# Cross-attention over a context, causal self-attention and a gated feed-forward stage

A Trainium2 kernel in raw Bass, and a series of changes to it. Each change is traced through the code, then its result is given.

The kernel projects 64 context chunks into keys and values and runs 64 cross-attention heads; a second attention and a gated stage follow. In the head loop the PE issues 16 score steps per head, with the row maxima of later heads and the projections of later chunks placed between them. ACT takes exponentials and copies out key and value chunks, the DVE reduces maxima and forms key remainders, Pool clips and copies value heads, and SP moves key parts through DRAM. The PSUM bank `kps` alternates in heads 0 to 43 between a key chunk (`i + KLEAD`) and a value chunk (`i + VLEAD`). Counting semaphores order everything: `k_ps`, `k_1` and `k_r` for keys, `v_ps` and `v_out` for values, `max_ps` and `max_red` for maxima.

## The inputs

The reference program's inputs, by name, type and shape:

~~~text
x: float32 [4, 256, 256]
ctx_768: float32 [4, 4096, 192]
L0_xattn_Wq: float32 [256, 256]
L0_xattn_bq: float32 [256]
L0_xattn_Wk: float32 [192, 256]
L0_xattn_bk: float32 [256]
L0_xattn_Wv: float32 [192, 256]
L0_xattn_bv: float32 [256]
L0_xattn_Wo: float32 [256, 256]
L0_xattn_bo: float32 [256]
L0_attn_Wk: float32 [256, 256]
L0_attn_Wq: float32 [256, 256]
L0_attn_Wv: float32 [256, 256]
L0_attn_Wo: float32 [256, 256]
L0_attn_bo: float32 [256]
L0_attn_kln_g: float32 [16]
L0_attn_kln_b: float32 [16]
L0_attn_qln_g: float32 [16]
L0_attn_qln_b: float32 [16]
L0_ffn_slot_init: float32 [64, 256]
L0_ffn_w1: float32 [512, 128]
L0_ffn_b1: float32 [128]
L0_ffn_w2: float32 [128, 64]
L0_ffn_b2: float32 [64]
L0_ffn_tau: float32 [1]
L0_ffn_Wih: float32 [768, 256]
L0_ffn_Whh: float32 [768, 256]
L0_ffn_bih: float32 [768]
L0_ffn_bhh: float32 [768]
L0_ffn_wq: float32 [256, 64]
L0_ffn_bq: float32 [64]
L0_ffn_wk: float32 [256, 64]
L0_ffn_bk: float32 [64]
L0_ffn_wv: float32 [256, 256]
L0_ffn_bv: float32 [256]
L0_ffn_ln_g: float32 [256]
L0_ffn_ln_b: float32 [256]
L0_ffn_wvp: float32 [256, 256]
L0_ffn_bvp: float32 [256]
L0_ffn_wo: float32 [256, 256]
L0_ffn_bo: float32 [256]
~~~

## The kernel

This version passes the check below. Parts that the changes do not touch are left out, as marked.

~~~python
from contextlib import ExitStack
import concourse.bass as bass
from concourse import mybir
ALU = mybir.AluOpType
ACT = mybir.ActivationFunctionType
F32 = mybir.dt.float32
BF16 = mybir.dt.bfloat16
I32 = mybir.dt.int32
AX = mybir.AxisListType
P = 128
B, T, D = 4, 256, 256
S, C = 4096, 192
H = 16
DH = D // H
NT = B * T // P
QT = T // P
NH = B * H
C2 = C - P
CH = 256
NCH = B * S // CH
KLEAD, VLEAD = 20, 17
ST = 16
LEAD = 4
CLIP = 10000.0
EPS = 1e-5
SL = 64
FH = 128
QS = D // 4
NEAR = 9800.0
def build(nc, a, out):
    with ExitStack() as ctx:
        def sb(name, shape, dt=F32):
            return ctx.enter_context(nc.sbuf_tensor(name, shape, dt))
        banks = ctx.enter_context(ExitStack())
        def psum(name, n=1):
            shape = [P, 512] if n == 1 else [P, n, 512]
            return banks.enter_context(nc.psum_tensor(name, shape, F32))
        def sem(name):
            return ctx.enter_context(nc.semaphore(name))
# ... lines 40 to 42 left out
        misc = psum("misc")
        kps = psum("kps")
        banks.close()
        setA, setB = psum("setA", 4), psum("setB", 4)
# ... lines 47 to 170 left out
        kscr = nc.dram_tensor("kscr", [D, 3, B * S], BF16, kind="Internal").ap()
        qscr1 = nc.dram_tensor("qscr1", [D, 3, B * T], BF16, kind="Internal").ap()
        qscr2 = nc.dram_tensor("qscr2", [D, B * T], BF16, kind="Internal").ap()
        qscr3 = nc.dram_tensor("qscr3", [D, B * T], BF16, kind="Internal").ap()
# ... lines 175 to 185 left out
        stacks_in = [sem(f"stacks_in{n}") for n in range(4)]
        vh_ready = sem("vh_ready")
        max_ps, max_red = sem("max_ps"), sem("max_red")
        m_row, m_clip, m_1, m_res, m_2, m_3 = (sem(f"m_{n}") for n in ("row", "clip", "1", "res", "2", "3"))
# ... lines 190 to 201 left out
        kqT_ps, kT_out, qT_out = sem("kqT_ps"), sem("kT_out"), sem("qT_out")
        v2_zero, a_ps, a_max, a_part, sel_set, shT_ps, shT_out, a_exp, p_used, o2_rc, o2_out = (
            sem(f"a_{n}") for n in ("zero", "ps", "max", "part", "sel", "shT_ps", "shT_out", "exp", "p_used",
                                    "o_recip", "o_out"))
        sm_out, cv_ps, cv_out, tau_out = (sem(n) for n in ("sm_out", "cv_ps", "cv_out", "tau_out"))
# ... lines 207 to 223 left out
        def wait(eng, s, value):
            if not (isinstance(value, int) and value <= 0):
                eng.wait_ge(s, value)
        def wait_alone(eng, s, value):
            wait(eng, s, value)
            if not isinstance(value, int):
                eng.sem_inc(passed[eng], 1)
        @block.sync
        def _(sp):
            def load_ctx(slot, c):
                src = a["ctxT"][bass.ds(c, 1), :, :].rearrange("o c t -> (o c) t")
                sp.dma_start(ctx4[:, slot, 0, :], src[0:P, :]).then_inc(ctx_in[slot], 16)
                sp.dma_start(ctx4[0:C2, slot, 1, :], src[P:C, :]).then_inc(ctx_in[slot], 16)
# ... lines 237 to 254 left out
            def write_k(par, c):
                wait_alone(sp, k_3, c + 1)
                for g in range(2):
                    sp.dma_start(kscr[g * P:(g + 1) * P, :, bass.ds(c * CH, CH)],
                                 kparts[:, par, g, :, :]).then_inc(kscr_w[par], 16)
            def load_stacks(b, h, slot):
                done = stacks_in[slot]
                rows, cols = bass.ds(h * DH, DH), bass.ds(b * S, S)
                sp.dma_start(kst[0:48, slot, :], kscr[rows, :, cols].rearrange("d r t -> (d r) t")).then_inc(done, 16)
                for n, r in enumerate((0, 1, 0)):
                    sp.dma_start(kst[48 + 16 * n:64 + 16 * n, slot, :],
                                 kscr[rows, r:r + 1, cols].rearrange("d r t -> (d r) t")).then_inc(done, 16)
                cols = bass.ds(b * T, T)
                sp.dma_start(qst[0:48, slot, :], qscr1[rows, :, cols].rearrange("d r t -> (d r) t")).then_inc(done, 16)
                for n, scr in enumerate((qscr2, qscr2, qscr3)):
                    sp.dma_start(qst[48 + 16 * n:64 + 16 * n, slot, :], scr[rows, cols]).then_inc(done, 16)
            def early_job(c, slot):
                wait_alone(sp, v_ps, c + 1)
                load_ctx(slot, c + 4)
                write_k(slot % 2, c)
# ... lines 275 to 300 left out
            sp.wait_ge(k_ps, 19)
            load_ctx(2, VLEAD + 1)
            write_k(0, 18)
            sp.wait_ge(k_ps, 20)
            load_ctx(3, VLEAD)
            write_k(1, 19)
            load_stacks(0, 2, 2)
            def head(it, u, k_job, v_job, k_load, v_load, ahead):
                i = it * 4 + u
                if ahead:
                    j = i + 3
                    wait_alone(sp, st_ps, ST * i)
                    wait_alone(sp, kscr_w[0], 32 * (it * 2 + 10 + u // 2) if k_job else 16 * NCH)
                    wait_alone(sp, kscr_w[1], 32 * (it * 2 + 9 + u % 2 + u // 2) if k_job else 16 * NCH)
                    load_stacks(j // H, j % H, (u + 3) % 4)
                if k_job:
                    wait_alone(sp, k_ps, i + KLEAD + 1)
                    if k_load:
                        load_ctx(u % 2, i + KLEAD + 2)
                    write_k(u % 2, i + KLEAD)
                if v_load:
                    wait_alone(sp, v_ps, i + VLEAD + 1)
                    load_ctx(2 + (u + 1) % 2, i + VLEAD + 2)
            for u in range(4):
                head(0, u, True, True, True, True, True)
            for name, row in bias.items():
                sp.dma_start(row, a[name].rearrange("(o n) -> o n", o=1)).then_inc(rows_in, 16)
# ... lines 328 to 337 left out
            with sp.Fori(1, 10, 1) as it:
                for u in range(4):
                    head(it, u, True, True, True, True, True)
            for u in range(4):
                head(10, u, True, True, u < 2, True, True)
            for u in range(4):
                head(11, u, False, u < 3, False, u < 1, True)
            for u in range(4):
                head(12, u, False, False, False, False, True)
            sp.wait_ge(vh_ready, 3 * H + 1)
            for name, dst in wt.items():
                sp.dma_start(dst, a[name].rearrange("(c p) n -> p c n", p=P)).then_inc(late_in, 16)
            with sp.Fori(13, 15, 1) as it:
                for u in range(4):
                    head(it, u, False, False, False, False, True)
            head(15, 0, False, False, False, False, True)
            for n in range(4):
                sp.wait_ge(x_new, 8 + n + 1)
# ... lines 356 to 358 left out
        def _(pool):
# ... lines 360 to 392 left out
            def k_second(c, par):
                wait_alone(pool, k_r, c + 1)
                pool.tensor_copy(kparts[:, par, :, 1, :], kres[:, par, :, :]).then_inc(k_2, 1)
            def k_third(c, par):
                wait_alone(pool, k_2, c + 1)
                pool.tensor_tensor(kparts[:, par, :, 2, :], kres[:, par, :, :], kparts[:, par, :, 1, :],
                                   ALU.subtract).then_inc(k_3, 1)
            def add_bias(k):
                pool.wait_ge(ln_xn, NT * (k + 1))
                for n in range(4):
                    xs = x_sb[:, 2 * n:2 * n + 2, :]
                    pool.tensor_tensor(xs, xs, bo[:, k, :].unsqueeze(1).to_broadcast([P, 2, D]),
                                       ALU.add).then_inc(x_bias, 1)
            def copy_vh(slot, half, h, i):
                pool.tensor_copy(vh[:, slot, :, 0:DH],
                                 v_sb[:, bass.ds(half * 32, 32), bass.ds(h * DH, DH)]).then_inc(vh_ready, 1)
            with pool.Fori(0, KLEAD // 2, 1) as n:
                k_third(2 * n, 0)
                k_third(2 * n + 1, 1)
            pool.wait_ge(bo_in, 32)
            add_bias(0)
            pool.wait_ge(v_out, VLEAD)
            pool.wait_ge(rest_set, 16)
            copy_vh(0, 0, 0, 0)
            def head(it, u, k_job, v_job, ahead):
                i = it * 4 + u
                wait_alone(pool, flag_set, i + 1)
                clipping = pool.value_load(flag[96:97, 0:1])
                with pool.If(clipping != 0):
                    with pool.Fori(0, ST // 8, 1) as half:
                        for s in range(8):
                            n = i * ST + half * 8 + s
                            p = prob[:, s, :].rearrange("p (n q) -> p n q", n=2)
                            bound = low[:, :].unsqueeze(1).to_broadcast([P, 2, T])
                            wait_alone(pool, exp_done, n + 1)
                            pool.tensor_scalar(p, p, 1.0, None, ALU.min).then_inc(clip_step, 1)
                            wait_alone(pool, low_set, i + 1)
                            wait_alone(pool, clip_step, 3 * n + 1)
                            pool.tensor_tensor(p, p, bound, ALU.subtract).then_inc(clip_step, 1)
                            wait_alone(pool, clip_step, 3 * n + 2)
                            pool.tensor_scalar(p, p, 0.0, None, ALU.max).then_inc(clip_step, 1)
                            wait_alone(pool, clip_step, 3 * n + 3)
                            pool.tensor_tensor(p, p, bound, ALU.add).then_inc(clip_done, 1)
                with pool.Else():
                    pool.sem_inc(clip_step, 3 * ST)
                    pool.sem_inc(clip_done, ST)
                if ahead:
                    wait_alone(pool, v_out, i + VLEAD if v_job else NCH)
                    wait_alone(pool, pv_done, 8 * i)
                    copy_vh((u + 1) % 2, ((i + 1) // H) % 2, (i + 1) % H, i + 1)
                if k_job:
                    k_second(i + KLEAD, u % 2)
                    k_third(i + KLEAD, u % 2)
            for u in range(4):
                head(0, u, True, True, True)
            with pool.Fori(1, 11, 1) as it:
                for u in range(4):
                    head(it, u, True, True, True)
            for u in range(4):
                head(11, u, False, True, True)
            with pool.Fori(12, 15, 1) as it:
                for u in range(4):
                    head(it, u, False, False, True)
            for u in range(4):
                head(15, u, False, False, u < 3)
            pool.wait_ge(vh_ready, NH)
            pool.memset(v2e, 0.0).then_inc(v2_zero, 1)
            pool.wait_ge(pv_done, 8 * NH)
# ... lines 461 to 470 left out
        def _(act):
            def norm_sd(k):
                act.wait_ge(ln_ag, NT * (k + 1))
                act.activation(rstd[:, :, 0], mv[:, :, 1], ACT.Sqrt, bias=epsc[:, :]).then_inc(ln_sq, 1)
            def turned(k):
                for n in range(2):
                    act.wait_ge(xnT_ps, 4 * k + n + 1)
                    act.activation(xnT[:, 0, n * 512:(n + 1) * 512], st[n][:, :], ACT.Copy).then_inc(xnT_act, 1)
            def k_first(c, par, before):
                wait(act, k_ps, c + 1)
                wait(act, kscr_w[par], 32 * before)
                act.activation(kparts[:, par, :, 0, :], kps[:, :].rearrange("p (g t) -> p g t", g=2),
                               ACT.Copy).then_inc(k_1, 1)
            def v_copy(bank, c):
                wait(act, v_ps, c + 1)
                act.activation(v_sb[:, bass.ds((c * 2) % 64, 2), :].rearrange("p n d -> p (n d)"),
                               bank[:, :], ACT.Copy).then_inc(v_out, 1)
            k_first(0, 0, 0)
            v_copy(mxb[1], 0)
            act.wait_ge(consts, 11)
            norm_sd(0)
            k_first(1, 1, 0)
            v_copy(mxb[1], 1)
            turned(0)
            act.wait_ge(q_full, 4)
            act.activation(q1, q_sb, ACT.Copy).then_inc(q_1, 1)
            for c in range(2, 4):
                k_first(c, c % 2, c // 2)
                v_copy(mxb[1], c)
            with act.Fori(1, 4, 1) as n:
                for u in range(4):
                    k_first(n * 4 + u, u % 2, n * 2 + u // 2)
                    v_copy(mxb[1], n * 4 + u)
            k_first(16, 0, 8)
            act.wait_ge(qscr_w, 160)
            v_copy(mxb[1], 16)
            for c in range(17, KLEAD):
                k_first(c, c % 2, c // 2)
            def head(it, u, k_job, v_job):
                i = it * 4 + u
                for s in range(ST):
                    wait(act, st_ps, i * ST + s + 1)
                    if s % 2 == 0:
                        wait(act, pv_done, i * 8 + s // 2 - 3)
                    act.activation(prob[:, s % 8, :], st[bank_of[s]][:, :], ACT.Exp).then_inc(exp_done, 1)
                    if s == 1:
                        wait(act, low_ps, i + 1)
                        wait(act, clip_done, ST * i)
                        act.activation(low[:, :], misc[:, 0:T], ACT.Exp, bias=negclip[:, :]).then_inc(low_set, 1)
                    if s == 5 and k_job:
                        k_first(i + KLEAD, u % 2, it * 2 + u // 2 + KLEAD // 2)
                    if s == 13 and v_job:
                        wait(act, vh_ready, i + 1)
                        v_copy(kps, i + VLEAD)
            for u in range(4):
                head(0, u, True, True)
            with act.Fori(1, 11, 1) as it:
                for u in range(4):
                    head(it, u, True, True)
            for u in range(4):
                head(11, u, False, u < 3)
            with act.Fori(12, 16, 1) as it:
                for u in range(4):
                    head(it, u, False, False)
            act.wait_ge(head_out, NH)
            turned(1)
            norm_sd(1)
            turned(2)
            for t in range(NT):
                act.wait_ge(kq_c, t + 1)
                if t >= 4:
                    act.wait_ge(kq_var, t - 3)
                act.activation(sq[:, t % 4, :, :], kqc[:, t, :, :], ACT.Square).then_inc(kq_sq, 1)
                if t % 2:
                    n = t // 2
                    act.wait_ge(v2_ps, n + 1)
                    act.wait_ge(v2_zero, 2)
                    for e, v2 in enumerate((v2e, v2o)):
                        act.activation(
                            v2[:, 2 * n:2 * n + 2, :].rearrange("p t (h e d) -> p t h e d", e=2, d=DH)[:, :, :, e, :],
                            (mxb[1], acc, misc, kps)[n][:, :].rearrange(
                                "p (t h e d) -> p t h e d", t=2, e=2, d=DH)[:, :, :, e, :],
                            ACT.Copy).then_inc(v2_out, 1)
                if t in (4, 7):
                    half = slice(4 * (t // 7), 4 * (t // 7) + 4)
                    act.wait_ge(kq_var, half.stop)
                    act.activation(hsd[:, half, :], hvar[:, half, :], ACT.Sqrt, bias=epsc[:, :],
                                   scale=1.0 / DH).then_inc(kq_sd, 1)
            act.wait_ge(gb_out, 1)
            for m in range(4):
                act.wait_ge(kqT_ps, 2 * m + 2)
                for e in range(2):
                    act.activation((qeT, qoT)[e][:, :, m * T:(m + 1) * T],
                                   (st[2], mxb[0])[m % 2][:, :].rearrange("p (g t) -> p g t", g=2), ACT.Identity,
                                   bias=gbp[:, 1 + e, 1:2], scale=gbp[:, 1 + e, 0:1]).then_inc(qT_out, 1)
            act.wait_ge(sel_set, 1)
            def shift_turned(b):
                at = (setB[:, 0:2, 3 * P:4 * P], setA[:, 2:4, 3 * P:4 * P])[b // 3]
                act.wait_ge(a_max, 8 * b + 14) if b < 3 else act.wait_ge(shT_ps, 1)
                act.activation(shT[:, b * T:(b + 1) * T].rearrange("p (n q) -> p n q", n=2), at,
                               ACT.Copy).then_inc(shT_out, 1)
            for b in range(3):
                shift_turned(b)
            for n in range(16):
                act.wait_ge(a_ps, 16 + n + 1)
                if n >= 2:
                    act.wait_ge(p_used, n - 1)
                act.activation(pexp[:, n % 2, :, :], setB[:, :, 0:3 * P], ACT.Exp).then_inc(a_exp, 1)
                if n == 0:
                    shift_turned(3)
            norm_sd(2)
            turned(3)
            act.wait_ge(cv_out, 1)
            for n in range(2):
                act.wait_ge(h_ps, n + 1)
                act.activation(hT[:, n * 512:(n + 1) * 512], (mxb[1], acc)[n][:, :], ACT.Gelu,
                               bias=cvec[:, :]).then_inc(h_out, 1)
            act.wait_ge(l_sub, 1)
            act.activation(lexp, lsub, ACT.Exp).then_inc(l_exp, 1)
            for r in range(2):
                act.wait_ge(g_ps, r + 1)
                act.activation(rz[:, r, :], (mxb[0], misc)[r][:, :], ACT.Sigmoid).then_inc(g_rz, 1)
            for r in range(2):
                act.wait_ge(g_sum, r + 1)
                act.activation(cand[:, r, :], snew[:, r, :], ACT.Tanh).then_inc(g_n, 1)
            for n in range(2):
                act.wait_ge(alT_ps, n + 1)
                act.activation(alphaT[:, 4 * n:4 * n + 4, :].rearrange("p t q -> p (t q)"),
                               (acc, st[0])[n][0:SL, :], ACT.Copy).then_inc(alT_out, 1)
            for n in range(2):
                act.wait_ge(v4_ps, n + 1)
                act.activation(v4[:, 2 * n:2 * n + 2, :].rearrange("p b d -> p (b d)"),
                               (mxb[1], acc)[n][0:SL, :], ACT.Copy).then_inc(v4_out, 1)
            act.wait_ge(c_sub, 1)
            act.activation(att, att, ACT.Exp).then_inc(c_exp, 1)
            act.wait_ge(y_ag, 2)
            act.activation(rstd[:, 0:2, 0], mv[:, 0:2, 1], ACT.Sqrt, bias=epsc[:, :]).then_inc(y_sd, 1)
# ... lines 608 to 612 left out
        def _(dve):
# ... lines 614 to 618 left out
            def k_rest(c, par):
                wait(dve, k_1, c + 1)
                wait(dve, k_3, c - 1)
                dve.tensor_tensor(kres[:, par, :, :], kps[:, :].rearrange("p (g t) -> p g t", g=2),
                                  kparts[:, par, :, 0, :], ALU.subtract).then_inc(k_r, 1)
            def norm(k):
                for j in range(NT):
                    if k > 0 and j % 2 == 0:
                        dve.wait_ge(x_new, 4 * (k - 1) + j // 2 + 1)
                    dve.bn_stats(stats[:, j, :], x_sb[:, j, :]).then_inc(ln_st, 1)
# ... lines 629 to 637 left out
            def turned(k):
                for n in range(2):
                    dve.wait_ge(xnT_ps, 4 * k + n + 3)
                    dve.tensor_copy(xnT[:, 1, n * 512:(n + 1) * 512], (st[2], mxb[0])[n][:, :]).then_inc(xnT_dve, 1)
            def early_rest(c, par):
                k_rest(c, par)
                wait(dve, k_r, c + 1)
                dve.tensor_copy(kparts[:, par, :, 1, :], kres[:, par, :, :]).then_inc(k_2, 1)
# ... lines 646 to 668 left out
            def reduce_step(j, par, s):
                if s == 0:
                    wait(dve, m_row, j - 1)
                wait(dve, max_ps, j * ST + s + 1)
                dve.reduce_max(mxp[:, par, s // 8, s % 8:s % 8 + 1], mxb[s % 2][:, :], AX.X).then_inc(max_red, 1)
# ... lines 674 to 701 left out
            SHIFT_AT = {LEAD + n: n for n in range(6)} | {12: 6, 13: 7}
            def max_step(it, u, s, near, far):
                i = it * 4 + u
                if s < LEAD and near:
                    reduce_step(i + 1, (u + 1) % 2, s + ST - LEAD)
                elif s >= LEAD and far:
                    reduce_step(i + 2, u % 2, s - LEAD)
                if SHIFT_AT.get(s) is not None and near:
                    shift_step(i + 1, (u + 1) % 4, SHIFT_AT[s])
            for s in range(ST - LEAD):
                reduce_step(0, 0, s)
            early_rest(18, 0)
            for s in range(ST):
                max_step(-1, 3, s, True, True)
                if s == 3:
                    early_rest(19, 1)
            def take_sums(i):
                wait(dve, fin_ps, i + 1)
                dve.reciprocal(rcp[:, :], done[:, :, DH]).then_inc(fin_rcp, 1)
            def normalise(i):
                wait(dve, fin_rcp, i + 1)
                dve.tensor_tensor(o_sb[:, bass.ds(i // H, 1), :, bass.ds(i % H * DH, DH)]
                                  .rearrange("p o q d -> p (o q) d"), done[:, :, 0:DH],
                                  rcp[:, :].unsqueeze(2).to_broadcast([P, QT, DH]), ALU.mult).then_inc(head_out, 1)
            done = misc[:, 0:64].rearrange("p (q d) -> p q d", q=2)
            def save_acc(i):
                wait(dve, pv_done, 8 * (i + 1))
                wait(dve, fin_ps, i)
                dve.tensor_copy(accs[:, :], acc[:, 0:T]).then_inc(acc_out, 1)
            def head(it, u, k_job, near, far):
                i = it * 4 + u
                first = isinstance(it, int) and i == 0
                wait(dve, flag_abs, i + 1)
                wait(dve, clip_done, ST * i)
                dve.tensor_scalar(flag[96:97, :], flagf[96:97, :], NEAR, None, ALU.is_gt).then_inc(flag_set, 1)
                for s in range(ST):
                    max_step(it, u, s, near, far)
                    if s == 2 and not first:
                        save_acc(i - 1)
                    if s == 6 and k_job:
                        k_rest(i + KLEAD, u % 2)
                    if s == 7 and not first:
                        take_sums(i - 1)
                    if s == 8 and not first:
                        normalise(i - 1)
            for u in range(4):
                head(0, u, True, True, True)
            with dve.Fori(1, 11, 1) as it:
                for u in range(4):
                    head(it, u, True, True, True)
            with dve.Fori(11, 15, 1) as it:
                for u in range(4):
                    head(it, u, False, True, True)
            for u in range(4):
                head(15, u, False, u < 3, u < 2)
            save_acc(NH - 1)
            take_sums(NH - 1)
            normalise(NH - 1)
            def add_out(k, banks):
                for n in range(4):
                    dve.wait_ge(out_ps, 4 * k + n + 1)
                    if k < 2:
                        dve.wait_ge(x_bias, 4 * k + n + 1)
                    xs = x_sb[:, 2 * n:2 * n + 2, :].rearrange("p t d -> p (t d)")
                    dve.tensor_tensor(xs, xs, banks[n][:, :], ALU.add).then_inc(x_new, 1)
            four = (mxb[1], acc, misc, kps)
            turned(1)
            add_out(0, four)
            norm(1)
            dve.wait_ge(gb_ps, 1)
            dve.tensor_scalar(gbp[:, :, :].rearrange("p n k -> p (n k)"), misc[:, 0:6], D ** -0.25, None,
                              ALU.mult).then_inc(gb_out, 1)
            turned(2)
            ring = (st[0], st[1], st[2], mxb[0])
            def kq_variance(t):
                dve.wait_ge(kq_sq, t + 1)
                dve.reduce_sum(hvar[:, t, :], sq[:, t % 4, :, :], AX.X).then_inc(kq_var, 1)
            def kq_recip(half):
                dve.wait_ge(kq_sd, half + 1)
                dve.reciprocal(hrs[:, 4 * half:4 * half + 4, :], hsd[:, 4 * half:4 * half + 4, :]).then_inc(kq_rs, 1)
            def kq_scale(t):
                dve.wait_ge(kq_rs, t // 4 + 1)
                dve.tensor_tensor(kqc[:, t, :, :], kqc[:, t, :, :],
                                  hrs[:, t, :].unsqueeze(2).to_broadcast([P, 2 * H, DH]), ALU.mult).then_inc(kq_n, 1)
# ... lines 786 to 808 left out
            def a_maxima(n):
                b, r = n // 4, n % 4
                bank = (setB, setA)[n % 2]
                dve.wait_ge(a_ps, n + 1)
                for qt in range(QT):
                    dve.tensor_reduce(amax[:, 2 * b + qt, :, r], bank[:, :, qt * P:(2 * qt + 1) * P], AX.X, ALU.max,
                                      negate=True).then_inc(a_max, 1)
            def a_shift(b):
                tok = slice(2 * b, 2 * b + 2)
# ... lines 818 to 820 left out
                if b == 0:
                    dve.wait_ge(sel_set, 1)
                dve.wait_ge(a_max, 8 * (b + 1))
                dve.tensor_copy(part[0], full).then_inc(a_part, 1)
                dve.wait_ge(a_part, 4 * b + 1)
# ... lines 826 to 830 left out
            def a_norm(u):
                bank, inv = setA[:, u % 2, :], arcp[u % 2]
                dve.wait_ge(p_used, 2 * u + 2)
                if u >= 2:
                    dve.wait_ge(o2_out, u - 1)
                dve.reciprocal(inv[:, :], bank[:, T:2 * T]).then_inc(o2_rc, 1)
                dve.wait_ge(o2_rc, u + 1)
                dve.tensor_tensor(xnT[:, u % 2, (u // 2) * T:(u // 2 + 1) * T], bank[:, 0:T], inv[:, :],
                                  ALU.mult).then_inc(o2_out, 1)
# ... lines 840 to 856 left out
            dve.wait_ge(cv_ps, 1)
            dve.tensor_copy(cvec[:, :], kps[:, 0:1]).then_inc(cv_out, 1)
            turned(3)
            dve.wait_ge(lg_ps, 1)
# ... lines 861 to 890 left out
            for r in range(2):
                nb = (kps, mxb[1])[r]
                dve.wait_ge(g_rz, r + 1)
                dve.tensor_tensor(cand[:, r, :], rz[:, r, 0:D], nb[:, D:2 * D], ALU.mult).then_inc(g_rh, 1)
# ... lines 895 to 922 left out
            dve.wait_ge(g_new, 2)
            dve.tensor_tensor(y, snew, kps[:, :].rearrange("p (r d) -> p r d", r=2), ALU.add).then_inc(y_out, 1)
            dve.wait_ge(y_out, 1)
            for r in range(2):
# ... lines 927 to 940 left out
            for m in range(2):
                dve.tensor_scalar(svT[:, m, :], st[1][:, m * T:(m + 1) * T], colv[:, 2, m:m + 1], None,
                                  ALU.add).then_inc(sv_out, 1)
            add_out(2, (st[2], mxb[0], misc, kps))
        @block.tensor
        def _(pe):
            def turn(k, src, ready, per):
                for n in range(4):
                    c, half = n // 2, n % 2
                    bank = (st[0], st[1], st[2], mxb[0])[n]
                    for j in range(4):
                        t = half * 4 + j
                        if c == 0:
                            pe.wait_ge(ready, per(t))
                        tr = pe.matmul(bank[:, j * P:(j + 1) * P], src(t, c), ident[:, :], start=True, stop=True)
                    tr.then_inc(xnT_ps, 1)
            def normed(t, c):
                return xn[:, t, c * P:(c + 1) * P]
            def project_k(slot, g):
                for n in range(2):
                    rows = P if n == 0 else C2 + 1
                    mm = pe.matmul(kps[:, g * CH:(g + 1) * CH], wk[0:rows, n, g * P:(g + 1) * P],
                                   ctx4[0:rows, slot, n, :], start=(n == 0), stop=(n == 1))
                if g == 1:
                    mm.then_inc(k_ps, 1)
            def project_v(bank, slot, t):
                for n in range(2):
                    rows = P if n == 0 else C2 + 1
                    mm = pe.matmul(bank[:, t * D:(t + 1) * D], ctx4[0:rows, slot, n, t * P:(t + 1) * P],
                                   wv[0:rows, n, :], start=(n == 0), stop=(n == 1))
                if t == 1:
                    mm.then_inc(v_ps, 1)
            def max_step(j, slot, s):
                qt, n = s // 8, s % 8
                wait(pe, max_red, j * ST + s - 1)
                pe.matmul(mxb[s % 2][:, :], qst[0:96, slot, qt * P:(qt + 1) * P],
                          kst[0:96, slot, n * 512:(n + 1) * 512], start=True, stop=True).then_inc(max_ps, 1)
            def max_ahead(it, u, s, near, far):
                i = it * 4 + u
                if s < LEAD and near:
                    max_step(i + 1, (u + 1) % 4, s + ST - LEAD)
                elif s >= LEAD and far:
                    if s == LEAD:
                        wait(pe, stacks_in[(u + 2) % 4], 128 * (it + (u + 2) // 4 + 1))
                    max_step(i + 2, (u + 2) % 4, s - LEAD)
                if s == 11 and near:
                    wait(pe, m_3, i + 2)
                    wait(pe, head_out, i)
# ... lines 989 to 993 left out
            def early_job(c, round_, slot):
                wait(pe, ctx_in[slot], 32 * round_ + 32)
                wait(pe, k_r, c)
                for g in range(2):
                    project_k(slot, g)
                wait(pe, v_out, c)
                for t in range(2):
                    project_v(mxb[1], slot, t)
            pe.wait_ge(rows_set, 3)
            pe.wait_ge(w_in, 16 * 6)
# ... lines 1004 to 1022 left out
            def late_k(c):
                pe.wait_ge(ctx_in[c % 4], 32 * 5)
                pe.wait_ge(k_r, c)
                for g in range(2):
                    project_k(c % 4, g)
            late_k(17)
            pe.wait_ge(q_full, 4)
            pe.wait_ge(stacks_in[0], 128)
            pe.wait_ge(v_out, VLEAD)
            for s in range(ST - LEAD):
                max_step(0, 0, s)
# ... lines 1034 to 1038 left out
            def pv_group(i, par, g):
                wait(pe, exp_done, i * ST + 2 * g + 2)
                wait(pe, clip_done, i * ST + 2 * g + 2)
                for r in range(4):
                    n = 4 * g + r
                    mm = pe.matmul(acc[32 * r:32 * r + 32, 0:T], vh[:, par, n, :],
                                   prob[:, (n // 2) % 8, (n % 2) * T:(n % 2 + 1) * T],
                                   start=(g == 0), stop=(g == 7), skip_group_check=True)
                mm.then_inc(pv_done, 1)
            def finish(i):
                wait(pe, acc_out, i + 1)
                for qt in range(QT):
                    mm = pe.matmul(misc[:, qt * 32:qt * 32 + DH + 1], accs[:, qt * P:(qt + 1) * P], gsum[:, :],
                                   start=True, stop=True)
                mm.then_inc(fin_ps, 1)
            def head(it, u, k_job, v_job, near, far):
                i = it * 4 + u
                first = isinstance(it, int) and i == 0
                for s in range(ST):
                    if s == 0:
                        wait(pe, shift_set, i + 1)
                        wait(pe, exp_done, i * ST - 3)
                    elif s == 1:
                        wait(pe, exp_done, i * ST)
                    elif s >= 3:
                        wait(pe, exp_done, i * ST + (s - 2 if s < 15 else 14))
                    for n in range(2):
                        mm = pe.matmul(st[bank_of[s]][:, n * T:(n + 1) * T],
                                       kst[0:99, u, (2 * s + n) * P:(2 * s + n + 1) * P], qst[0:99, u, :],
                                       start=True, stop=True)
                    mm.then_inc(st_ps, 1)
                    max_ahead(it, u, s, near, far)
                    if s == 0:
                        wait(pe, flag_abs, i + 1)
                        pe.matmul(misc[:, 0:T], shrow[0:99, :], qst[0:99, u, :],
                                  start=True, stop=True).then_inc(low_ps, 1)
                    if s == 1 and not first:
                        for g in (6, 7):
                            pv_group(i - 1, (u + 1) % 2, g)
                    if s in (2, 4) and k_job:
                        if s == 2:
                            wait(pe, ctx_in[u % 2], 32 * (it * 2 + u // 2 + 6))
                            wait(pe, k_r, i + KLEAD)
                            wait(pe, v_out, i + VLEAD)
                        project_k(u % 2, (s - 2) // 2)
                    if s in (10, 12) and v_job:
                        if s == 10:
                            wait(pe, ctx_in[2 + (u + 1) % 2], 32 * (it * 2 + u // 2 + 6))
                            wait(pe, k_r, i + KLEAD + 1 if k_job else NCH)
                            wait(pe, v_out, i + VLEAD)
                        project_v(kps, 2 + (u + 1) % 2, (s - 10) // 2)
                    if s in (5, 9, 13):
                        if s == 5:
                            wait(pe, vh_ready, i + 1)
                            wait(pe, acc_out, i)
                        for g in range(2):
                            pv_group(i, u % 2, (s - 5) // 2 + g)
                    if s == 4 and not first:
                        wait(pe, low_set, i + 1)
                        finish(i - 1)
            pe.wait_ge(ones_set, 1 + 16 * 3)
            for u in range(4):
                head(0, u, True, True, True, True)
            with pe.Fori(1, 11, 1) as it:
                for u in range(4):
                    head(it, u, True, True, True, True)
            for u in range(4):
                head(11, u, False, u < 3, True, True)
            with pe.Fori(12, 15, 1) as it:
                for u in range(4):
                    head(it, u, False, False, True, True)
            for u in range(4):
                head(15, u, False, False, u < 3, u < 2)
            for g in (6, 7):
                pv_group(NH - 1, 1, g)
            finish(NH - 1)
            four = (mxb[1], acc, misc, kps)
            pe.wait_ge(late_in, 16 * len(wt))
            pe.wait_ge(rows_in, 16 * len(bias))
            pe.wait_ge(rest_set, 16)
            pe.wait_ge(small_in, 16 * 12)
            turn(1, lambda t, c: o_sb[:, t // 2, t % 2, c * P:(c + 1) * P], head_out, lambda t: NH)
            pe.wait_ge(xnT_act, 4)
            pe.wait_ge(xnT_dve, 4)
            for n in range(4):
                for j in range(2):
                    t = 2 * n + j
                    to = four[n][:, j * D:(j + 1) * D]
                    for c in range(2):
# ... lines 1128 to 1153 left out
            for m in range(4):
                for which in range(2):
                    bank = ring[which * 2 + m % 2]
                    if m >= 2:
                        pe.wait_ge(qT_out if which else kT_out, 2 * (m - 1) if which else m - 1)
                    for g in range(2):
                        for j in range(2):
# ... lines 1161 to 1165 left out
            def a_scores(n):
# ... lines 1167 to 1171 left out
                if n >= 2:
                    pe.wait_ge(a_max, 2 * (n - 1))
                    if n in (8, 12):
                        pe.wait_ge(shT_out, n // 4 - 1)
# ... lines 1176 to 1187 left out
            def a_turn(b, bank):
                pe.wait_ge(a_part, 4 * b + 4)
                for qt in range(QT):
                    tr = pe.matmul(bank[:, qt, 3 * P:4 * P], aparts[:, 2 * b + qt, :], identb[:, :],
                                   start=(b == 3), stop=True, skip_group_check=True)
                if b == 3:
                    tr.then_inc(shT_ps, 1)
            def a_shifted(n):
                b, r = n // 4, n % 4
                g, e = r // 2, r % 2
                tok = b * T
                q = (qeT, qoT)[e]
                pe.wait_ge(shT_out, 4 if b == 3 else 3)
                if n > 0:
                    pe.wait_ge(a_exp, n)
# ... lines 1203 to 1218 left out
            def a_values(n):
# ... lines 1220 to 1222 left out
                pe.wait_ge(a_exp, n + 1)
                if e == 0 and u >= 2:
                    pe.wait_ge(o2_out, u - 1)
                for which in range(2):
                    for kt in range(QT):
                        for j in range(4):
                            h = 8 * g + 2 * j
                            seen = (v2e, v2o)[e][:, 2 * b + kt, h * DH:(h + 2) * DH]
                            mm = pe.matmul(setA[32 * j:32 * j + 32, u % 2, which * T + kt * P:(which + 1) * T],
                                           halfones[:, e, :] if which else seen,
                                           pexp[:, n % 2, j, kt * T:kt * T + T - kt * P],
                                           start=(which == 0 and e == 0 and kt == 0), stop=(e == 1 and kt == 1),
                                           skip_group_check=True)
                mm.then_inc(p_used, 1)
# ... lines 1237 to 1242 left out
            for n in range(1, 16):
                a_scores(n)
            pe.wait_ge(a_max, 30)
            pe.wait_ge(sel_set, 13)
            a_shifted(0)
# ... lines 1248 to 1264 left out
            for c in range(2):
                pe.matmul(kps[:, 0:1], wt["L0_ffn_w1"][:, 2 + c, :], smean[:, 1, c:c + 1], start=(c == 0), stop=False)
            pe.matmul(kps[:, 0:1], bias["L0_ffn_b1"], ones[0:1, 0:1], start=False, stop=True).then_inc(cv_ps, 1)
            turn(3, normed, ln_xn, lambda t: 2 * NT + t + 1)
            pe.wait_ge(xnT_act, 8)
# ... lines 1270 to 1282 left out
            bih, bhh = bias["L0_ffn_bih"], bias["L0_ffn_bhh"]
            gates = ((mxb[0], kps), (misc, mxb[1]))
            for r in range(2):
                rzb, nb = gates[r]
# ... lines 1287 to 1358 left out
            for b in range(B):
                mm = pe.matmul(kps[(b % 2) * SL:(b % 2 + 1) * SL, (b // 2) * D:(b // 2 + 1) * D],
                               attT[:, b // 2, (b % 2) * SL:(b % 2 + 1) * SL], v4[:, b, :], start=True, stop=True)
            mm.then_inc(cm_ps, 1)
            last = (st[2], mxb[0], misc, kps)
            for n in range(4):
                if n == 3:
# ... lines 1366 to 1396 left out
def kernel(**inputs):
# ... lines 1398 to 1411 left out
    aps = {k: nc.dram_tensor("in_" + k, v.shape, mybir.dt.from_np(v.dtype), kind="ExternalInput").ap()
           for k, v in arrays.items()}
    out = nc.dram_tensor("out", (B, T, D), F32, kind="ExternalOutput").ap()
# ... lines 1415 to 1418 left out
~~~

## The check

Each version is built for the chip and then run in the instruction-level simulator with its race detector on. The run must end, and the outputs must be finite and agree with the reference within bounds. A version can fail by a data race (a PSUM bank conflict among them), a semaphore race, a deadlock, NaN or inf, wrong values, a read of memory that it has not written, or a refusal by the build. The simulator fills memory that was never written with NaN and refuses most reads of bytes that still belong to an earlier tile.

## Change 1, to the kernel above

~~~diff
--- before.py
+++ after.py
@@ -738,7 +738,7 @@
                     max_step(it, u, s, near, far)
                     if s == 2 and not first:
                         save_acc(i - 1)
-                    if s == 6 and k_job:
+                    if s == 9 and k_job:
                         k_rest(i + KLEAD, u % 2)
                     if s == 7 and not first:
                         take_sums(i - 1)
~~~

The DVE's call of `k_rest` in `head` moves from step 6 to step 9, so that it follows `take_sums` and `normalise` rather than preceding them. Two things are to be checked: whether the DVE can reach `k_rest` without needing anything that the PE issues after its step-10 wait on `k_r`, and whether `kps` keeps the key chunk until `k_rest` has read it.

Ahead of `k_rest` in head `i` the DVE now passes its step-9 reduction, `take_sums(i - 1)` and `normalise(i - 1)`. The reduction waits for `max_ps` at `(i + 2) * ST + 6`, supplied by the PE's step 9, whose own wait is `max_red` at `(i + 2) * ST + 4`, the DVE's step 7. `take_sums` waits for `fin_ps` at `i`, raised by `finish(i - 1)` at PE step 4; `normalise` waits on the DVE's own `fin_rcp`. `k_rest` needs `k_1` at `i + 21`, from ACT step 5 after PE step 4, and `k_3` at `i + 19`, from Pool's chunk `i + 18`. These printed waits use nothing later than PE step 9; the body of `shift_step`, which the DVE also passes at steps 4 to 9, is left out.

The two `project_k` halves enter `kps` at PE steps 2 and 4. The next printed write is `project_v(kps, ...)` at step 10, behind `wait(pe, k_r, i + KLEAD + 1 if k_job else NCH)`. With `k_job` that value is `i + 21`, the count `k_rest(i + 20)` gives on completion, so the keys stay until the later read ends.

Verdict: it passes the check.

Result: the version passed the check.

## Change 2, to the kernel above

~~~diff
--- before.py
+++ after.py
@@ -566,7 +566,7 @@
             act.wait_ge(sel_set, 1)
             def shift_turned(b):
                 at = (setB[:, 0:2, 3 * P:4 * P], setA[:, 2:4, 3 * P:4 * P])[b // 3]
-                act.wait_ge(a_max, 8 * b + 14) if b < 3 else act.wait_ge(shT_ps, 1)
+                act.wait_ge(shT_ps, b + 1)
                 act.activation(shT[:, b * T:(b + 1) * T].rearrange("p (n q) -> p n q", n=2), at,
                                ACT.Copy).then_inc(shT_out, 1)
             for b in range(3):
~~~

In `shift_turned`, the ACT's wait on `a_max` for the first three batches is replaced by a wait on `shT_ps` for `b + 1`, and the last batch's count changes from 1 to 4. Two things are to be checked: whether `a_turn` raises `shT_ps` to every count that `shift_turned` awaits, and whether each `shT_out` increment can arrive before the PE's `a_scores` and `a_shifted` need it.

`a_turn` has one increment of `shT_ps`, under `if b == 3:`, while `shift_turned` now asks for 1, 2, 3 and 4. The wait for batch 0 can therefore be met only by the turn of batch 3, which stands behind `pe.wait_ge(a_part, 4 * b + 4)`, a count of 16. The `a_part` counts run four per batch, and `a_shift(3)` starts its four after `dve.wait_ge(a_max, 8 * (b + 1))`, a count of 32. `a_maxima` adds two per score group, so 32 needs `a_maxima(15)`, which waits for `a_ps` at 16.

The PE issues the groups through `for n in range(1, 16):`, and `a_scores(8)` waits for `shT_out` at 1, which only `shift_turned(0)` supplies. The circle closes: PE holds at group 8 for ACT, ACT holds for the turn of batch 3, that turn needs the DVE's maxima of group 15, and group 15 is queued behind group 8. `a_shifted` is never reached.

A second fault is that counts 2 to 4 have no increments at all; ACT stops earlier, on count 1.

Verdict: it deadlocks.

Result: the version deadlocked.

~~~text
DeadlockException: Deadlock detected!
simulate(): machine quiescent with 59 timeline(s) still parked — deadlock:
  core 0 I-1134: parked on SemWait { wait: SyncWait { sync_type: semaphore, id: 172, ant_name: Some("x_new"), wait_mode: sem_ge_imm, wait_value: Some(9), wait_reg: None }, receive_overhead_ns: 0 }
  core 0 I-13173: parked on DeviceAcquire { device: Engine { engine: PE, component: WAIT_STAGE }, role: OTHER, parts: DeviceParts { mask: 65535, mode: 0 } }
  core 0 I-13173: parked on SemWait { wait: SyncWait { sync_type: semaphore, id: 192, ant_name: Some("a_shT_out"), wait_mode: sem_ge_imm, wait_value: Some(1), wait_reg: None }, receive_overhead_ns: 29 }
  core 0 I-13174: parked on DeviceAcquire { device: Engine { engine: PE, component: WAIT_STAGE }, role: OTHER, parts: DeviceParts { mask: 65535, mode: 0 } }
[cut]
~~~

## Change 3, on top of change 1

~~~diff
--- before.py
+++ after.py
@@ -506,7 +506,7 @@
             v_copy(mxb[1], 16)
             for c in range(17, KLEAD):
                 k_first(c, c % 2, c // 2)
-            def head(it, u, k_job, v_job):
+            def head(it, u, k_job, v_before):
                 i = it * 4 + u
                 for s in range(ST):
                     wait(act, st_ps, i * ST + s + 1)
@@ -517,13 +517,13 @@
                         wait(act, low_ps, i + 1)
                         wait(act, clip_done, ST * i)
                         act.activation(low[:, :], misc[:, 0:T], ACT.Exp, bias=negclip[:, :]).then_inc(low_set, 1)
-                    if s == 5 and k_job:
+                    if s == 8 and k_job:
                         k_first(i + KLEAD, u % 2, it * 2 + u // 2 + KLEAD // 2)
-                    if s == 13 and v_job:
-                        wait(act, vh_ready, i + 1)
-                        v_copy(kps, i + VLEAD)
+                    if s == 0 and v_before:
+                        wait(act, vh_ready, i)
+                        v_copy(kps, i - 1 + VLEAD)
             for u in range(4):
-                head(0, u, True, True)
+                head(0, u, True, u > 0)
             with act.Fori(1, 11, 1) as it:
                 for u in range(4):
                     head(it, u, True, True)
@@ -1075,18 +1075,18 @@
                     if s == 1 and not first:
                         for g in (6, 7):
                             pv_group(i - 1, (u + 1) % 2, g)
-                    if s in (2, 4) and k_job:
-                        if s == 2:
+                    if s in (3, 7) and k_job:
+                        if s == 3:
                             wait(pe, ctx_in[u % 2], 32 * (it * 2 + u // 2 + 6))
                             wait(pe, k_r, i + KLEAD)
                             wait(pe, v_out, i + VLEAD)
-                        project_k(u % 2, (s - 2) // 2)
-                    if s in (10, 12) and v_job:
-                        if s == 10:
+                        project_k(u % 2, (s - 3) // 4)
+                    if s in (11, 15) and v_job:
+                        if s == 11:
                             wait(pe, ctx_in[2 + (u + 1) % 2], 32 * (it * 2 + u // 2 + 6))
                             wait(pe, k_r, i + KLEAD + 1 if k_job else NCH)
                             wait(pe, v_out, i + VLEAD)
-                        project_v(kps, 2 + (u + 1) % 2, (s - 10) // 2)
+                        project_v(kps, 2 + (u + 1) % 2, (s - 11) // 4)
                     if s in (5, 9, 13):
                         if s == 5:
                             wait(pe, vh_ready, i + 1)
~~~

The PE's `project_k` and `project_v` halves move to later steps, ACT's `k_first` moves to step 8, and each head's `v_copy` moves to step 0 of the next head under `v_before`. Two things are to be checked: whether `k_first`, `k_rest` and `v_copy` each read `kps` before its next overwrite, and whether the heads given `v_before` copy every projected chunk, bringing `v_out` to `NCH`.

In head `i` the PE writes key halves into `kps` at steps 3 and 7, the first behind `wait(pe, v_out, i + VLEAD)`. `k_first` reads at ACT step 8 and `k_rest` at DVE step 9, giving `k_r` `i + 21`, which `project_v` awaits at step 11. Where the value copy is issued, every reader precedes the next overwrite.

On the PE, `head(11, u, False, u < 3, True, True)` ends `v_job` at head 46, so chunks 17 to 63 are projected. ACT copies each chunk one head later, which requires heads 1 to 47. Its `head(11, u, False, u < 3)` gives `v_before` only up to head 46. The 17 copies before the heads plus 46 leave `v_out` at 63, with chunk 63 still in `kps`.

Pool's head 47 waits for `v_out` at 47 + 17 = 64 ahead of `copy_vh`. `vh_ready` stays at 1 + 47 = 48, while the PE's head 48 waits for 49 at step 5. No step-6 scores or maxima are issued, so ACT and SP park on `st_ps` and the DVE on `max_ps`.

Verdict: it deadlocks.

Result: the version deadlocked.

~~~text
DeadlockException: Deadlock detected!
simulate(): machine quiescent with 6 timeline(s) still parked — deadlock:
  The program has branches, so an instruction said to be still to come may never run.
  Core 0: PL is stuck at I-3916 (EventSemaphore, just before kernel.py:407): v_out (Sem136) is 63 and must be >= 64. Everything found on this core that adds to it has run; ACT I-6630 (Activation, kernel.py:486) is the last in program order.
  Core 0: ACT is stuck at I-6766 (EventSemaphore, just before kernel.py:515): st_ps (Sem156) is 774 and must be >= 775. PE I-11579 (Matmult, kernel.py:1066) adds 1 on each pass of its loop, and PE is stuck in that loop at I-11661; 127 more instructions would add to it.
[cut]
~~~

## Change 4, on top of change 1

~~~diff
--- before.py
+++ after.py
@@ -506,7 +506,7 @@
             v_copy(mxb[1], 16)
             for c in range(17, KLEAD):
                 k_first(c, c % 2, c // 2)
-            def head(it, u, k_job, v_job):
+            def head(it, u, k_job, v_before):
                 i = it * 4 + u
                 for s in range(ST):
                     wait(act, st_ps, i * ST + s + 1)
@@ -517,18 +517,18 @@
                         wait(act, low_ps, i + 1)
                         wait(act, clip_done, ST * i)
                         act.activation(low[:, :], misc[:, 0:T], ACT.Exp, bias=negclip[:, :]).then_inc(low_set, 1)
-                    if s == 5 and k_job:
+                    if s == 8 and k_job:
                         k_first(i + KLEAD, u % 2, it * 2 + u // 2 + KLEAD // 2)
-                    if s == 13 and v_job:
-                        wait(act, vh_ready, i + 1)
-                        v_copy(kps, i + VLEAD)
+                    if s == 0 and v_before:
+                        wait(act, vh_ready, i)
+                        v_copy(kps, i - 1 + VLEAD)
             for u in range(4):
-                head(0, u, True, True)
+                head(0, u, True, u > 0)
             with act.Fori(1, 11, 1) as it:
                 for u in range(4):
                     head(it, u, True, True)
             for u in range(4):
-                head(11, u, False, u < 3)
+                head(11, u, False, True)
             with act.Fori(12, 16, 1) as it:
                 for u in range(4):
                     head(it, u, False, False)
@@ -1075,18 +1075,18 @@
                     if s == 1 and not first:
                         for g in (6, 7):
                             pv_group(i - 1, (u + 1) % 2, g)
-                    if s in (2, 4) and k_job:
-                        if s == 2:
+                    if s in (3, 7) and k_job:
+                        if s == 3:
                             wait(pe, ctx_in[u % 2], 32 * (it * 2 + u // 2 + 6))
                             wait(pe, k_r, i + KLEAD)
                             wait(pe, v_out, i + VLEAD)
-                        project_k(u % 2, (s - 2) // 2)
-                    if s in (10, 12) and v_job:
-                        if s == 10:
+                        project_k(u % 2, (s - 3) // 4)
+                    if s in (11, 15) and v_job:
+                        if s == 11:
                             wait(pe, ctx_in[2 + (u + 1) % 2], 32 * (it * 2 + u // 2 + 6))
                             wait(pe, k_r, i + KLEAD + 1 if k_job else NCH)
                             wait(pe, v_out, i + VLEAD)
-                        project_v(kps, 2 + (u + 1) % 2, (s - 10) // 2)
+                        project_v(kps, 2 + (u + 1) % 2, (s - 11) // 4)
                     if s in (5, 9, 13):
                         if s == 5:
                             wait(pe, vh_ready, i + 1)
~~~

The `kps` projections move to steps 3, 7, 11 and 15, `k_first` to step 8, and `v_copy` to the next head's step 0, with `v_before` true throughout iteration 11. Two things are to be checked: whether `v_copy` runs exactly once for each chunk from `VLEAD` to `NCH - 1`, and whether the `k_r` and `v_out` waits order every reuse of `kps` without a cycle.

ACT copies chunks 0 to 16 before its heads. `head(0, u, True, u > 0)` then enables heads 1 to 3, the `Fori` heads 4 to 43, and `head(11, u, False, True)` heads 44 to 47. Head `i` copies chunk `i + 16`, so chunks 17 to 63 are copied once each, matching the PE's `v_job` heads 0 to 46. `v_out` ends at 64, the count that Pool's heads 47 to 62 await.

With `k_job`, `v_out` at `i + 17` opens `project_k` at step 3; its half at step 7 lifts `k_ps` to `i + 21`, `k_first` and `k_rest` read, and `k_r` at `i + 21` opens `project_v` at step 11. Heads 44 to 46 have no key chunk, and `v_out` at `i + 17` guards their `project_v`. Step 15 lifts `v_ps` to `i + 18`, and the next head's step-0 copy gives `v_out` `i + 18` before that head's step 3.

ACT step 8 needs PE step 8's scores and `pv_done` from PE step 5; DVE step 9 needs PE step 9's `max_ps`. The step-0 copy needs `v_ps` from the previous head, PE step 0's scores and `vh_ready` at `i` from Pool's `copy_vh` for head `i - 1`. Every supplier precedes the wait it releases, so no cycle forms.

Verdict: it passes the check.

Result: the version passed the check.

## Change 5, on top of change 4

~~~diff
--- before.py
+++ after.py
@@ -738,7 +738,7 @@
                     max_step(it, u, s, near, far)
                     if s == 2 and not first:
                         save_acc(i - 1)
-                    if s == 9 and k_job:
+                    if s == 6 and k_job:
                         k_rest(i + KLEAD, u % 2)
                     if s == 7 and not first:
                         take_sums(i - 1)
~~~

The DVE's call of `k_rest` in `head` returns from step 9 to step 6, while ACT's `k_first` stays at step 8 and the PE's second `project_k` half at step 7. Two things are to be checked: whether the PE and ACT can reach `k_1` with `max_red` held at the DVE's step-6 count, and whether `take_sums` and `normalise`, queued behind `k_rest`, supply nothing that `k_1` depends on.

Before `k_rest` at step 6 the DVE has reduced index 2 of head `i + 2`, so `max_red` is held at `(i + 2) * ST + 3`. From step 4 on, the PE's step `s` issues `max_step` with index `s - 4` and needs `(i + 2) * ST + s - 5`. The held count admits steps up to 8; step 9 would need one more. By step 8 the second `project_k` half has lifted `k_ps` to `i + 21`, and `st_ps` has reached `i * ST + 9`. ACT's step 8 asks for those two counts, for `pv_done` at `8 * i + 1`, which PE step 5 exceeds with groups 0 and 1, and for `kscr_w` of chunks up to `i + 18`. `k_first` therefore raises `k_1`.

`take_sums` feeds `fin_rcp` to `normalise`, which raises `head_out`. The PE awaits `head_out` at `i` only under `if s == 11 and near:`, three steps beyond step 8. `finish(i - 1)` at step 4 and `pv_group` at step 5 need `acc_out` at `i`, from `save_acc(i - 1)` at DVE step 2, ahead of `k_rest`. With `k_1` raised and `k_3` at `i + 19` from Pool's chunk `i + 18`, `k_rest` finishes, and the step-7 reduction lets PE step 9 proceed.

Verdict: it passes the check.

Result: the version passed the check.
